# A change to a kernel

A Trainium2 kernel in raw Bass. Each change is traced through the code before it is run; then its result is given, and at the end why.

## The inputs

From the reference program:

~~~python
kernel_name = 'mk_adj_resnorm_d2_adj_r2_705a81'
~~~

The reference program's inputs, by name, type and shape:

~~~text
x: float32 [16, 512, 256]
adj: float32 [512, 512]
L0_gnn_weight: float32 [256, 256]
L0_gnn_bias: float32 [256]
L1_gnn_w_qkv: float32 [256, 768]
L1_gnn_w_proj: float32 [256, 256]
L1_gnn_b_proj: float32 [256]
L1_gnn_ln_gamma: float32 [256]
L1_gnn_ln_beta: float32 [256]
~~~

## The kernel

This version passes the check below. Parts that the changes do not touch are left out, as marked.

~~~python
import concourse.bass as bass
from concourse import mybir
from contextlib import ExitStack
def gcn_attention_resnorm_kernel(nc: bass.Bass, x, adj, w_gcn, b_gcn, w_qkv, w_proj, b_proj, ln_gamma, ln_beta, out):
    f32, f32r, bf16 = mybir.dt.float32, mybir.dt.float32r, mybir.dt.bfloat16
    ALU, ACT, AX = mybir.AluOpType, mybir.ActivationFunctionType, mybir.AxisListType
    B, N, D = x.shape
    P = 128
    T = N // P
    C = D // P
    HD = 32
    G = C
    J = P // HD
    H = G * J
    SCALE = float(HD) ** -0.5
    EPS = 1e-5
    NEG = -1e30
    KS = 3 * HD
    KC = KS + 2
    SLOTS = 16
    QUAD = J * T
    TILES = G * QUAD
    UNITS = TILES // 2
    ST_BANKS = 3
    MS_RING, PT_RING = 4, 4
    LN1_STEPS, LN2_STEPS = 12, 34
    LOADS = 3 * 16
    x_v = x.rearrange("b (t p) i -> b p t i", p=P)
    out_v = out.rearrange("b (t p) i -> b p t i", p=P)
    def minus(b, k):
        return b - k if isinstance(b, int) else (b[0], b[1] - k)
    def live(b):
        return not isinstance(b, int) or 0 <= b < B
    def parity(b):
        return (b if isinstance(b, int) else b[1]) % 2
    def index(b):
        return b if isinstance(b, int) else b[0] * 2 + b[1]
    def upto(per, b, k):
        return per * b + k if isinstance(b, int) else b[0] * (2 * per) + (per * b[1] + k)
    def clipped(per, b, k):
        return min(upto(per, b, k), per * B) if isinstance(b, int) else upto(per, b, k)
    def upto_parity(per, b, k):
        return per * (b // 2) + k if isinstance(b, int) else b[0] * per + (per * (b[1] // 2) + k)
    def wait(eng, sem, value):
        if not isinstance(value, int) or value > 0:
            eng.wait_ge(sem, value)
    with ExitStack() as ctx:
        def sb(name, shape, dt=f32):
            return ctx.enter_context(nc.sbuf_tensor(name, shape, dt))
        def sem(name):
            return ctx.enter_context(nc.semaphore(name))
        at_hi, at_lo = (sb(f"at_{p}", [P, T, N], f32r) for p in ("hi", "lo"))
        negmask = sb("negmask", [P, T, N], bf16)
        negmask_t = sb("negmask_t", [P, T, N], bf16)
        ident_b = sb("ident_b", [P, P], bf16)
        wg_hi, wg_lo = (sb(f"wg_{p}", [P, C, D], f32r) for p in ("hi", "lo"))
        wq_hi, wq_lo = (sb(f"wq_{p}", [P, C, 3 * D], f32r) for p in ("hi", "lo"))
        wp_hi, wp_lo = (sb(f"wp_{p}", [P, C, D], f32r) for p in ("hi", "lo"))
        ident = sb("ident", [P, P])
        gamma, beta = sb("gamma", [P, D]), sb("beta", [P, D])
        bias_g, bias_p = sb("bias_g", [P, D]), sb("bias_p", [P, D])
        x_raw = sb("x_raw", [P, 2, D])
        x_hi, x_lo = (sb(f"x_{p}", [P, T, D], f32r) for p in ("hi", "lo"))
        xb = sb("xb", [P, T, D])
# ... lines 65 to 72 left out
        pt = sb("pt", [P, PT_RING, 2, N])
        ot_hi, ot_lo = (sb(f"ot_{p}", [P, G, N], f32r) for p in ("hi", "lo"))
        o = sb("o", [P, T, D])
        res = sb("res", [P, T, D])
        neg_max = sb("neg_max", [P, 2, TILES])
        sums, ln_sums = sb("sums", [P, TILES]), sb("ln_sums", [P, TILES])
# ... lines 79 to 82 left out
        mean_var = [sb(f"mean_var{n}", [P, T, 2]) for n in range(3)]
        var_eps, root, rstd = ([sb(f"{s}{n}", [P, T]) for n in range(3)] for s in ("var_eps", "root", "rstd"))
        adj_raw = pt[:, 0:2, :, :].rearrange("p a b n -> p (a b) n")
        adj_row = pt[:, 2:4, :, :].rearrange("p a b n -> p (a b) n")
        wq_raw = y[:, :, :, :].rearrange("p a t d -> p (a t d)")[:, 0:C * 3 * D].rearrange("p (c d) -> p c d", c=C)
        yb_flat = yb[:, :, :, :].rearrange("p a t d -> p (a t) d")
        wg_raw, wp_raw = yb_flat[:, 0:C, :], yb_flat[:, C:2 * C, :]
        deg, deg_pos, deg_root, d_inv = (sums[:, n * T:(n + 1) * T] for n in range(4))
        ps = ctx.enter_context(nc.psum_tensor("ps", [P, 8, N], f32))
        ST, SA, AV, MISC = 0, 3, 5, 6
        adj_loaded, w_loaded, x_loaded, stored = (sem(n) for n in ("adj_loaded", "w_loaded", "x_loaded", "stored"))
        q_loaded, k_loaded = ([[sem(f"{n}_loaded{p}{g}") for g in range(G)] for p in range(2)] for n in "qk")
        c_loaded = [sem(f"c_loaded{g}") for g in range(G)]
        ident_made, ones_made, deg_step, root_made = (sem(n) for n in ("ident_made", "ones_made", "deg_step", "root_made"))
        adj_t_made, row_t_made, const_step, consts_made = (
            sem(n) for n in ("adj_t_made", "row_t_made", "const_step", "consts_made"))
        w_hi_set, w_lo_set = sem("w_hi_set"), sem("w_lo_set")
        z_sum, gcn_sum, yt_made, qk_sum, v_sum, proj_sum = (
            sem(n) for n in ("z_sum", "gcn_sum", "yt_made", "qk_sum", "v_sum", "proj_sum"))
        sa_made, ct_made, st_made, av_made = (sem(n) for n in ("sa_made", "ct_made", "st_made", "av_made"))
        z_hi_set, r_set, yt_hi_set, qk_hi_set, v_set, o_set = (
            sem(n) for n in ("z_hi_set", "r_set", "yt_hi_set", "qk_hi_set", "v_set", "o_set"))
# ... lines 105 to 107 left out
        x_hi_set, x_split, z_lo_set, yt_lo_set, qk_lo_set, ot_lo_set = (
            sem(n) for n in ("x_hi_set", "x_split", "z_lo_set", "yt_lo_set", "qk_lo_set", "ot_lo_set"))
# ... lines 110 to 113 left out
        def run(eng, step):
            for i in range(-2, 4):
                step(i)
            with eng.Fori(0, (B - 6) // 2) as r:
                step((r, 4))
                step((r, 5))
            for i in range(B - 2, B + 2):
                step(i)
        def ahead(eng, value):
            return value if isinstance(value, int) else eng.to_reg(value)
        def score_tile(k):
            return k // QUAD, k % QUAD // J, k % J
        def column(k):
            g, t, j = score_tile(k)
            return g * QUAD + j * T + t
        def misc_bank(number):
            return MISC + number % 2
        def st_bank(u, n):
            turn = 2 * u + n
            return ST + turn % ST_BANKS, max(h for h in range(turn - 2 * ST_BANKS, turn)
                                             if h % (2 * UNITS) % ST_BANKS == turn % ST_BANKS)
        def unit_of_slot(i, s):
            return (i, s - 12) if s >= 12 else (minus(i, 1), s + 4)
        def by_head(w):
            return w[:, :, 0:2 * D].rearrange("p c (g j d) -> p c g d j", j=J, d=HD)
        def as_stacked(w):
            return w[:, :, 0:2 * D].rearrange("p c (g d j) -> p c g d j", j=J, d=HD)
        weights = [(as_stacked(wq_hi)[:, c, g], as_stacked(wq_lo)[:, c, g], by_head(wq_raw)[:, c, g])
                   for c in range(C) for g in range(2 * G)] + [
                   (wq_hi[:, :, 2 * D:], wq_lo[:, :, 2 * D:], wq_raw[:, :, 2 * D:]),
                   (wp_hi[:, :, :], wp_lo[:, :, :], wp_raw)]
        @block.sync
        def _(sp):
            sp.dma_start(adj_raw, adj.rearrange("(t p) m -> p t m", p=P)).then_inc(adj_loaded, 16)
            sp.dma_start(wg_raw, w_gcn.rearrange("(c p) d -> p c d", p=P)).then_inc(w_loaded, 16)
            sp.dma_start(wp_raw, w_proj.rearrange("(c p) d -> p c d", p=P)).then_inc(w_loaded, 16)
            sp.dma_start(wq_raw, w_qkv.rearrange("(c p) d -> p c d", p=P)).then_inc(w_loaded, 16)
            for tile, row in ((bias_g, b_gcn), (bias_p, b_proj), (gamma, ln_gamma), (beta, ln_beta)):
                sp.dma_start(tile[:, :], row.partition_broadcast(P)).then_inc(w_loaded, 16)
            def load_x(b, h):
                if live(b):
                    free, biased = ahead(sp, upto(T, b, 2 * h)), ahead(sp, upto(2, b, h))
                    sp.wait_ge(adj_loaded, 16)
                    wait(sp, x_split, free)
                    wait(sp, xb_set, biased)
                    sp.dma_start(x_raw[:, :, :], x_v[index(b)][:, 2 * h:2 * h + 2, :]).then_inc(x_loaded, 16)
            def load_c(b, g):
                if live(b):
                    sp.wait_ge(c_rows_set, upto(G, b, g + 1))
                    for n in range(2):
                        row = q_stack[parity(b)][KS + n:KS + n + 1, g * J:(g + 1) * J, :]
                        sp.dma_start(row.rearrange("o j (t p) -> o (j t) p", p=P).bitcast(f32),
                                     c_rows[n * QUAD:(n + 1) * QUAD, :].bitcast(f32)).then_inc(c_loaded[g], 16)
            def load_stack(b, g, which):
                if live(b):
                    split = ahead(sp, upto(2 * G, b, 2 * g + which + 1))
                    free = ahead(sp, upto(2 * UNITS, minus(b, 2), (g + 1) * 2 * UNITS // G))
                    sp.wait_ge(qk_lo_set, split)
                    wait(sp, st_made, free)
                    stack = (q_stack, k_stack)[which][parity(b)]
                    done = (q_loaded, k_loaded)[which][parity(b)][g]
                    parts = ((stage_hi, stage_lo, stage_hi), (stage_hi, stage_hi, stage_lo))[which]
                    for n, part in enumerate(parts):
                        sp.dma_start(stack[n * HD:(n + 1) * HD, g * J:(g + 1) * J, :].bitcast(f32),
                                     part[:, which, :].bitcast(f32)).then_inc(done, 16)
            def store(b):
                if live(b):
                    given = ahead(sp, upto(T, b, T))
                    sp.wait_ge(adj_loaded, 16)
                    sp.wait_ge(res_set, given)
                    sp.dma_start(out_v[index(b)], res[:, :, :]).then_inc(stored, 16)
            def step(i):
                load_x(minus(i, -2), 0)
                load_c(minus(i, 1), 1)
                load_x(minus(i, -2), 1)
                load_stack(minus(i, -1), 0, 0)
                load_stack(minus(i, -1), 0, 1)
                load_c(i, 0)
                load_stack(minus(i, -1), 1, 0)
                load_stack(minus(i, -1), 1, 1)
                store(minus(i, 2))
            run(sp, step)
            sp.wait_ge(stored, 16 * B)
        @block.tensor
        def _(pe):
            def split_sum(dst, pairs):
                terms = [(a, b) for (ah, al), (bh, bl) in pairs for a, b in ((ah, bh), (al, bh), (ah, bl))]
                for n, (a, b) in enumerate(terms):
                    last = nc.tensor.matmul(dst, a, b, start=n == 0, stop=n == len(terms) - 1)
                return last
            pe.wait_ge(ident_made, 2)
            pe.wait_ge(adj_loaded, 16)
            for m in range(T):
                for t in range(T):
                    last = nc.tensor.transpose(ps[:, m, t * P:(t + 1) * P], adj_raw[:, t, m * P:(m + 1) * P], ident[:, :])
            last.then_inc(adj_t_made, 1)
            pe.wait_ge(const_step, T)
            for m in range(T):
                for t in range(T):
                    last = nc.tensor.transpose(ps[:, 4 + m, t * P:(t + 1) * P], adj_row[:, t, m * P:(m + 1) * P], ident[:, :])
            last.then_inc(row_t_made, 1)
            pe.wait_ge(consts_made, 1)
            pe.wait_ge(w_lo_set, len(weights))
            pe.wait_ge(ones_made, 2)
            def aggregate(b, c, half):
                if live(b):
                    if half == 0:
                        wait(pe, qk_lo_set, upto(2 * G, minus(b, 1), c + 1))
                    if c == 0:
                        pe.wait_ge(x_split, upto(T, b, 2 * half + 2))
                    cols = slice(c * P, (c + 1) * P)
                    terms = [(p, q) for t in (2 * half, 2 * half + 1)
                             for p, q in ((x_hi[:, t, cols], at_hi[:, t, :]), (x_lo[:, t, cols], at_hi[:, t, :]),
                                          (x_hi[:, t, cols], at_lo[:, t, :]))]
                    for n, (p, q) in enumerate(terms):
                        last = nc.tensor.matmul(ps[:, misc_bank(c), :], p, q, start=half == 0 and n == 0,
                                                stop=half == 1 and n == len(terms) - 1)
                    if half == 1:
                        last.then_inc(z_sum, 1)
            def gcn(b, t):
                if live(b):
                    h, n = t // 2, t % 2
                    if n == 0:
                        pe.wait_ge(z_lo_set, upto(C, b, C))
                        wait(pe, qk_lo_set, upto(2 * G, minus(b, 1), h + 3))
                    rows, dst = slice(t * P, (t + 1) * P), ps[:, misc_bank(h), n * D:(n + 1) * D]
                    last = split_sum(dst, [((z_hi[:, c, rows], z_lo[:, c, rows]), (wg_hi[:, c, :], wg_lo[:, c, :]))
                                           for c in range(C)])
                    if n == 1:
                        last.then_inc(gcn_sum, 1)
            def transpose_y(b, c):
                if live(b):
# ... lines 246 to 250 left out
                    for t in range(T):
                        last = nc.tensor.transpose(ps[:, misc_bank(c), t * P:(t + 1) * P],
                                                   y[:, parity(b), t, c * P:(c + 1) * P], ident[:, :])
                    last.then_inc(yt_made, 1)
            def queries_keys(b, g, which):
                if live(b):
                    if g == 0 and which == 0:
                        pe.wait_ge(yt_lo_set, upto(C, b, C))
                    if g:
                        pe.wait_ge(qk_lo_set, upto(2 * G, b, which + 1))
                        pe.wait_ge(z_lo_set, clipped(C, minus(b, -1), which + 1))
                    elif which:
                        wait(pe, o_set, upto(2, minus(b, 3), 2))
                    cols = slice(which * D + g * P, which * D + (g + 1) * P)
                    split_sum(ps[:, misc_bank(2 * g + which), :],
                              [((wq_hi[:, c, cols], wq_lo[:, c, cols]), (yt_hi[:, c, :], yt_lo[:, c, :]))
                               for c in range(C)]).then_inc(qk_sum, 1)
# ... lines 268 to 277 left out
            def project(b, h):
                if live(b):
# ... lines 280 to 288 left out
                    for n in range(2):
                        rows, dst = slice((2 * h + n) * P, (2 * h + n + 1) * P), ps[:, misc_bank(h), n * D:(n + 1) * D]
                        last = split_sum(dst, [((ot_hi[:, c, rows], ot_lo[:, c, rows]), (wp_hi[:, c, :], wp_lo[:, c, :]))
                                               for c in range(C)])
                    last.then_inc(proj_sum, 1)
            def wait_turn(b, turn):
                before = turn - 2
                if before == 4:
                    wait(pe, c_rows_set, upto(G, minus(b, 1), 2))
                elif before == 21:
                    wait(pe, c_rows_set, upto(G, b, 1))
                else:
                    tile = before if before < 4 else before - 1 if before < 21 else before - 2
                    value = upto(TILES, b, tile + 1)
                    wait(pe, row_max, min(value, TILES * B) if isinstance(value, int) else value)
            def score(b, k):
                if live(b):
                    g, t, j = score_tile(k)
                    if k % QUAD == 0:
                        pe.wait_ge(q_loaded[parity(b)][g], upto_parity(LOADS, b, LOADS))
                        pe.wait_ge(k_loaded[parity(b)][g], upto_parity(LOADS, b, LOADS))
                    turn = k if k < 4 else k + 1 if k < 20 else k + 2
                    wait_turn(b, turn)
                    nc.tensor.matmul(ps[:, SA + turn % 2, :], q_stack[parity(b)][0:KS, g * J + j, t * P:(t + 1) * P],
                                     k_stack[parity(b)][0:KS, g * J + j, :], start=True, stop=True).then_inc(sa_made, 1)
            def transpose_c(b, g):
                if live(b):
                    turn = (21, 4)[g]
                    pe.wait_ge(c_step, upto(3 * G, b, 3 * g + 3))
                    wait_turn(minus(b, -g), turn)
                    nc.tensor.transpose(ps[0:2 * QUAD, SA + turn % 2, 0:P],
                                        c_parts[:, g, :, :].rearrange("p h c -> p (h c)").bitcast(f32),
                                        ident[:, :]).then_inc(ct_made, 1)
            def score_t(b, u):
                if live(b):
# ... lines 324 to 345 left out
            def step(i):
                first, front, back = minus(i, -2), minus(i, -1), minus(i, 2)
                for s in range(SLOTS):
                    score_t(*unit_of_slot(i, s))
                    score(i, 2 * s)
                    score(i, 2 * s + 1)
                    if s % 2 == 1:
                        n = (s - 15) % 16 // 2
                        weigh(i if s == 15 else minus(i, 1), n // T, n % T)
                    if s == 0:
                        values(i, 1)
                    if s in (1, 4):
                        project(back, s // 4)
                    if s == 3:
                        transpose_y(front, 1)
                        transpose_y(front, 0)
                    if s in (5, 6):
                        queries_keys(front, 0, s - 5)
                    if 7 <= s < 11:
                        aggregate(first, (s - 7) // 2, (s - 7) % 2)
                    if s in (11, 12):
                        queries_keys(front, 1, s - 11)
                    if s in (13, 14):
                        gcn(first, 2 * s - 26)
                        gcn(first, 2 * s - 25)
                    if s == 15:
                        values(front, 0)
                    if s == 1:
                        transpose_c(minus(i, 1), 1)
                    if s == 9:
                        transpose_c(i, 0)
            run(pe, step)
        @block.scalar
        def _(act):
            act.wait_ge(deg_step, 3)
            nc.scalar.activation(deg_root[:, :], deg[:, :], ACT.Sqrt).then_inc(root_made, 1)
            nc.scalar.preload_act_table_set("natural_log_exp_and_others")
            act.wait_ge(w_loaded, 16 * 7)
            for hi, _, raw in weights:
                nc.scalar.activation(hi, raw, ACT.Copy).then_inc(w_hi_set, 1)
            act.wait_ge(w_lo_set, len(weights))
            def z_hi_part(b, c):
                if live(b):
                    act.wait_ge(z_sum, upto(C, b, c + 1))
                    nc.scalar.activation(z_hi[:, c, :], ps[:, misc_bank(c), :], ACT.Copy).then_inc(z_hi_set, 1)
            def yt_hi_part(b, c):
                if live(b):
                    act.wait_ge(yt_made, upto(C, b, C - c))
                    nc.scalar.activation(yt_hi[:, c, :], ps[:, misc_bank(c), :], ACT.Copy).then_inc(yt_hi_set, 1)
            def qk_hi(b, g, which):
                if live(b):
                    act.wait_ge(qk_sum, upto(2 * G, b, 2 * g + which + 1))
                    loaded = (q_loaded, k_loaded)[which]
                    if g:
                        act.wait_ge(loaded[parity(b)][0], upto_parity(LOADS, b, LOADS))
                    else:
                        wait(act, loaded[1 - parity(b)][G - 1], upto_parity(LOADS, minus(b, 1), LOADS))
                    nc.scalar.activation(stage_hi[:, which, :], ps[:, misc_bank(2 * g + which), :], ACT.Copy,
                                         scale=(SCALE, 1.0)[which]).then_inc(qk_hi_set, 1)
            def v_copy(b, h):
                if live(b):
                    act.wait_ge(v_sum, upto(2, b, h + 1))
                    nc.scalar.activation(v[:, parity(b), 2 * h:2 * h + 2, :], ps[:, misc_bank(h), :], ACT.Copy).then_inc(v_set, 1)
            def ot_round(b, g):
                if live(b):
                    act.wait_ge(av_made, upto(G * T, b, (g + 1) * T))
                    wait(act, proj_sum, upto(2, b, 0))
                    nc.scalar.activation(ot_hi[:, g, :], ps[:, AV, :], ACT.Copy).then_inc(ot_hi_set, 1)
            def exp_t(b, u):
                if live(b):
                    for n in range(2):
                        act.wait_ge(st_made, upto(2 * UNITS, b, 2 * u + n + 1))
                        if n == 0:
                            wait(act, av_made, upto(G * T, b, (u - PT_RING) // 2 + 1))
                        nc.scalar.activation(pt[:, u % PT_RING, n, :], ps[:, st_bank(u, n)[0], :],
                                             ACT.Exp).then_inc(p_exp, 1)
            def exp_row(b, k):
                if live(b):
                    act.wait_ge(row_max, upto(TILES, b, k + 1))
                    col = slice(column(k), column(k) + 1)
                    nc.scalar.activation(neg_s[:, k % MS_RING, :], neg_s[:, k % MS_RING, :], ACT.Exp, bias=neg_max[:, parity(b), col],
                                         scale=-1.0, accum_out=sums[:, col]).then_inc(row_exp, 1)
            def ln_sum(b, g):
                if live(b):
                    act.wait_ge(row_exp, upto(TILES, b, (g + 1) * QUAD))
                    cols = slice(g * QUAD, (g + 1) * QUAD)
                    nc.scalar.activation(ln_sums[:, cols], sums[:, cols], ACT.Ln).then_inc(ln_sum_set, 1)
# ... lines 433 to 441 left out
            def step(i):
                first, front, last, back = minus(i, -2), minus(i, -1), minus(i, 1), minus(i, 2)
                for s in range(SLOTS):
                    exp_row(i if s else last, (2 * s - 2) % TILES)
                    if s in (0, 1):
                        v_copy(i, s)
                    if s == 4:
                        yt_hi_part(front, 1)
                        yt_hi_part(front, 0)
                    if s in (6, 7, 12, 13):
                        qk_hi(front, s // 12, s % 6)
                    if s in (6, 14):
                        ot_round(last, (s - 6) // 8)
                    exp_row(i if s else last, (2 * s - 1) % TILES)
                    if s in (9, 11):
                        z_hi_part(first, (s - 9) // 2)
                    if s == 1:
                        inverse_root(front, 0)
                    if s == 6:
                        inverse_root(back, 1)
                    if s == 14:
                        inverse_root(back, 2)
                    exp_t(*unit_of_slot(i, s))
                    if s == 0:
                        ln_sum(last, 1)
                    if s == 8:
                        ln_sum(i, 0)
            run(act, step)
        @block.vector
        def _(dve):
            deg_n, const_n = [0], [0]
            def deg_link(ins):
                deg_n[0] += 1
                ins.then_inc(deg_step, 1)
                dve.wait_ge(deg_step, deg_n[0])
            dve.wait_ge(adj_loaded, 16)
            deg_link(nc.vector.reduce_sum(d_inv[:, :], adj_raw, axis=AX.X))
            deg_link(nc.vector.tensor_scalar(deg_pos[:, :], d_inv[:, :], 0.0, None, ALU.is_gt))
            deg_link(nc.vector.tensor_scalar_max(deg[:, :], d_inv[:, :], 1e-30))
            nc.vector.tensor_scalar(negmask[:, :, :], adj_raw, 0.0, NEG, ALU.is_equal, ALU.mult)
            dve.wait_ge(root_made, 1)
            deg_link(nc.vector.reciprocal(d_inv[:, :], deg_root[:, :]))
            deg_link(nc.vector.tensor_tensor(deg_root[:, :], d_inv[:, :], d_inv[:, :], ALU.mult))
            deg_link(nc.vector.scalar_tensor_tensor(deg_root[:, :], deg_root[:, :], -0.5, deg[:, :], ALU.mult, ALU.mult))
            deg_link(nc.vector.scalar_tensor_tensor(d_inv[:, :], deg_root[:, :], 1.5, d_inv[:, :], ALU.add, ALU.mult))
            deg_link(nc.vector.tensor_tensor(d_inv[:, :], d_inv[:, :], deg_pos[:, :], ALU.mult))
            for t in range(T):
                nc.vector.tensor_scalar(adj_row[:, t, :], adj_raw[:, t, :], d_inv[:, t:t + 1], None,
                                        ALU.mult).then_inc(const_step, 1)
            const_n[0] = T
            dve.wait_ge(w_loaded, 16 * 7)
            nc.vector.tensor_copy(wg_hi[:, :, :], wg_raw).then_inc(const_step, 1)
            const_n[0] += 1
            dve.wait_ge(const_step, const_n[0])
            nc.vector.tensor_tensor(wg_lo[:, :, :], wg_raw, wg_hi[:, :, :].bitcast(f32), ALU.subtract)
            dve.wait_ge(ident_made, 2)
            nc.vector.tensor_copy(ident_b[:, :], ident[:, :])
            dve.wait_ge(adj_t_made, 1)
            nc.vector.tensor_scalar(negmask_t[:, :, :], ps[:, 0:4, :], 0.0, NEG, ALU.is_equal, ALU.mult)
            dve.wait_ge(row_t_made, 1)
            for m in range(T):
                nc.vector.tensor_scalar(at_hi[:, m, :], ps[:, 4 + m, :], d_inv[:, m:m + 1], None,
                                        ALU.mult).then_inc(const_step, 1)
                const_n[0] += 1
                dve.wait_ge(const_step, const_n[0])
                made = nc.vector.scalar_tensor_tensor(at_lo[:, m, :], ps[:, 4 + m, :], d_inv[:, m:m + 1],
                                                      at_hi[:, m, :].bitcast(f32), ALU.mult, ALU.subtract)
            made.then_inc(consts_made, 1)
            def split_x(b, t):
                if live(b):
                    if t == 0:
                        wait(dve, gcn_sum, upto(2, b, 0))
                    if t % 2 == 0:
                        dve.wait_ge(x_loaded, upto(32, b, 8 * t + 16))
                    raw = x_raw[:, t % 2, :]
                    nc.vector.tensor_copy(x_hi[:, t, :], raw).then_inc(x_hi_set, 1)
                    dve.wait_ge(x_hi_set, upto(T, b, t + 1))
                    nc.vector.tensor_tensor(x_lo[:, t, :], raw, x_hi[:, t, :].bitcast(f32),
                                            ALU.subtract).then_inc(x_split, 1)
            def r_add(b, h):
                if live(b):
                    dve.wait_ge(gcn_sum, upto(2, b, h + 1))
                    dve.wait_ge(xb_set, upto(2, b, h + 1))
                    wait(dve, yb_set, upto(2, minus(b, 2), h + 1))
                    tiles = slice(2 * h, 2 * h + 2)
                    nc.vector.tensor_tensor(y[:, parity(b), tiles, :].rearrange("p t d -> p (t d)"), ps[:, misc_bank(h), :],
                                            xb[:, tiles, :].rearrange("p t d -> p (t d)"), ALU.add).then_inc(r_set, 1)
            def o_add(b, h):
                if live(b):
                    dve.wait_ge(proj_sum, upto(2, b, h + 1))
                    wait(dve, ln2_step, upto(LN2_STEPS, minus(b, 1), 21))
                    tiles = slice(2 * h, 2 * h + 2)
                    nc.vector.tensor_tensor(o[:, tiles, :], ps[:, misc_bank(h), :].rearrange("p (t d) -> p t d", d=D),
                                            bias_p[:, :].unsqueeze(1).to_broadcast([P, 2, D]), ALU.add).then_inc(o_set, 1)
            def remainder(lo, hi, bank):
                return nc.vector.tensor_tensor(lo, ps[:, bank, :], hi.bitcast(f32), ALU.subtract)
            def z_lo_part(b, c):
                if live(b):
                    dve.wait_ge(z_hi_set, upto(C, b, c + 1))
                    remainder(z_lo[:, c, :], z_hi[:, c, :], misc_bank(c)).then_inc(z_lo_set, 1)
            def yt_lo_part(b, c):
                if live(b):
                    dve.wait_ge(yt_hi_set, upto(C, b, C - c))
                    remainder(yt_lo[:, c, :], yt_hi[:, c, :], misc_bank(c)).then_inc(yt_lo_set, 1)
            def qk_lo(b, g, which):
                if live(b):
                    dve.wait_ge(qk_hi_set, upto(2 * G, b, 2 * g + which + 1))
                    nc.vector.scalar_tensor_tensor(stage_lo[:, which, :], ps[:, misc_bank(2 * g + which), :], (SCALE, 1.0)[which],
                                                   stage_hi[:, which, :].bitcast(f32), ALU.mult,
                                                   ALU.subtract).then_inc(qk_lo_set, 1)
            def ot_lo_part(b, g):
                if live(b):
                    dve.wait_ge(ot_hi_set, upto(G, b, g + 1))
                    remainder(ot_lo[:, g, :], ot_hi[:, g, :], AV).then_inc(ot_lo_set, 1)
# ... lines 556 to 566 left out
            def c_row_copy(b, g):
                if live(b):
                    dve.wait_ge(ct_made, upto(G, b, g + 1))
                    wait(dve, c_loaded[1 - g], upto(32, b, 32 * g))
                    turn = (21, 4)[g]
                    nc.vector.tensor_copy(c_rows[:, :], ps[0:2 * QUAD, SA + turn % 2, 0:P]).then_inc(c_rows_set, 1)
# ... lines 573 to 583 left out
            def tile_stats(n, chain, src, tiles):
                for t in tiles:
                    nc.vector.bn_stats(stats[n][:, t, :], src[:, t, :]).then_inc(chain, 1)
# ... lines 587 to 604 left out
            def ln1_stats(b, h):
                if live(b):
                    dve.wait_ge(r_set, upto(2, b, h + 1))
                    tile_stats(0, ln1_step, y[:, parity(b), :, :], (2 * h, 2 * h + 1))
                    if h == 1:
                        finish_stats(0, ln1_step, LN1_STEPS, b, T)
            def ln1_finish(b):
                if live(b):
                    newton(0, ln1_step, LN1_STEPS, b, 9, ln1_root, upto(2, b, 2))
                    for t in range(T):
                        tile = y[:, parity(b), t, :]
                        nc.vector.tensor_scalar(tile, tile, mean_var[0][:, t, 0:1], rstd[0][:, t:t + 1], ALU.subtract,
                                                ALU.mult).then_inc(y_set, 1)
            def ln2_stats(b, h):
                if live(b):
                    dve.wait_ge(o_set, upto(2, b, h + 1))
                    tile_stats(1, ln2_step, o[:, :, :], (2 * h, 2 * h + 1))
                    if h == 1:
                        finish_stats(1, ln2_step, LN2_STEPS, b, T)
            def ln2_rstd(b):
                if live(b):
                    newton(1, ln2_step, LN2_STEPS, b, 9, ln2_root, upto(4, b, 2))
# ... lines 627 to 639 left out
            def ln2_residual(b, h):
                if live(b):
                    dve.wait_ge(ln2_step, upto(LN2_STEPS, b, 16 + 5 * h))
                    dve.wait_ge(yb_set, upto(2, b, h + 1))
                    tiles = slice(2 * h, 2 * h + 2)
                    nc.vector.tensor_tensor(res[:, tiles, :], res[:, tiles, :], yb[:, parity(b), tiles, :],
                                            ALU.add).then_inc(ln2_step, 1)
            def ln3_stats(b):
                if live(b):
                    dve.wait_ge(ln2_step, upto(LN2_STEPS, b, 22))
                    tile_stats(2, ln2_step, res[:, :, :], range(T))
                    finish_stats(2, ln2_step, LN2_STEPS, b, 22 + T)
            def ln3_finish(b):
                if live(b):
                    newton(2, ln2_step, LN2_STEPS, b, 31, ln2_root, upto(4, b, 4))
                    for t in range(T):
                        nc.vector.tensor_scalar(res[:, t, :], res[:, t, :], mean_var[2][:, t, 0:1], rstd[2][:, t:t + 1],
                                                ALU.subtract, ALU.mult).then_inc(res_set, 1)
            def step(i):
                first, front, last, back = minus(i, -2), minus(i, -1), minus(i, 1), minus(i, 2)
                for s in range(SLOTS):
                    if s in (2, 5):
                        o_add(back, s // 5)
                    if s in (14, 15):
                        r_add(first, s - 14)
                    if s == 4:
                        yt_lo_part(front, 1)
                        yt_lo_part(front, 0)
                    if s in (6, 7, 12, 13):
                        qk_lo(front, s // 12, s % 6)
                    if s == 1:
                        c_column(last, 1)
                    if s == 9:
                        c_column(i, 0)
                    if s == 2:
                        c_row_copy(last, 1)
                    if s == 10:
                        c_row_copy(i, 0)
                    if s in (6, 14):
                        ot_lo_part(last, (s - 6) // 8)
                    mask_and_max(i, 2 * s)
                    mask_and_max(i, 2 * s + 1)
                    if s in (9, 11):
                        z_lo_part(first, (s - 9) // 2)
                    if s in (15, 0):
                        ln1_stats(first if s else front, s // 15 ^ 1)
                    if s == 2:
                        ln1_finish(front)
                    if s in (3, 5):
                        ln2_stats(back, s // 4)
                    if s == 7:
                        ln2_rstd(back)
                    if s in (8, 10):
                        ln2_add(back, s // 2 - 4)
                    if s in (9, 11):
                        ln2_residual(back, s // 2 - 4)
                    if s == 13:
                        ln3_stats(back)
                    if s == 15:
                        ln3_finish(back)
                    if s in (1, 3, 5, 6):
                        split_x(minus(i, -2), (1, 3, 5, 6).index(s))
            run(dve, step)
        @block.gpsimd
        def _(pool):
            nc.gpsimd.memset(ident[:, :], 0.0).then_inc(ident_made, 1)
            pool.wait_ge(ident_made, 1)
            nc.gpsimd.affine_select(out=ident[:, :], in_=ident[:, :], compare_op=ALU.not_equal, fill=1.0, base=0,
                                    pattern=[[-1, P]], channel_multiplier=1).then_inc(ident_made, 1)
            pool.wait_ge(ident_made, 2)
            for n in range(2):
                wait(pool, ones_made, n)
                nc.gpsimd.memset(k_stack[n][KS:KC, :, :].bitcast(f32), 1.0).then_inc(ones_made, 1)
            pool.wait_ge(ones_made, 2)
            for n, (hi, lo, raw) in enumerate(weights):
                pool.wait_ge(w_hi_set, n + 1)
                nc.gpsimd.tensor_tensor(lo, raw, hi.bitcast(f32), ALU.subtract).then_inc(w_lo_set, 1)
            pool.wait_ge(consts_made, 1)
            pool.wait_ge(w_loaded, 16 * 7)
            def add_bias(b, h):
                if live(b):
                    pool.wait_ge(x_loaded, upto(32, b, 16 * h + 16))
                    wait(pool, r_set, upto(2, minus(b, 1), h + 1))
                    nc.gpsimd.tensor_tensor(xb[:, 2 * h:2 * h + 2, :], x_raw[:, :, :],
                                            bias_g[:, :].unsqueeze(1).to_broadcast([P, 2, D]), ALU.add).then_inc(xb_set, 1)
            def add_beta(b, h):
                if live(b):
                    if h == 0:
                        pool.wait_ge(y_set, upto(T, b, T))
                    wait(pool, ln2_step, upto(LN2_STEPS, minus(b, 2), 17 + 5 * h))
                    tiles = slice(2 * h, 2 * h + 2)
                    nc.gpsimd.tensor_tensor(yb[:, parity(b), tiles, :], y[:, parity(b), tiles, :],
                                            beta[:, :].unsqueeze(1).to_broadcast([P, 2, D]), ALU.add).then_inc(yb_set, 1)
            def step(i):
                first = minus(i, -2)
                for s in range(SLOTS):
                    if s in (1, 6):
                        add_bias(first, s // 6)
                    if s in (10, 12):
                        add_beta(i, s // 2 - 5)
            run(pool, step)
_INS = ['x', 'adj', 'L0_gnn_weight', 'L0_gnn_bias', 'L1_gnn_w_qkv', 'L1_gnn_w_proj', 'L1_gnn_b_proj',
        'L1_gnn_ln_gamma', 'L1_gnn_ln_beta']
def kernel(**inputs):
# ... lines 744 to 749 left out
    for name in _INS:
        a = _np.ascontiguousarray(inputs[name])
        arrays[f"in_{name}"] = a
        args.append(nc.dram_tensor(f"in_{name}", a.shape, _mybir.dt.from_np(a.dtype), kind="ExternalInput").ap())
    shape = arrays["in_x"].shape
    args.append(nc.dram_tensor("out_0", shape, _mybir.dt.float32, kind="ExternalOutput").ap())
# ... lines 756 to 759 left out
~~~

## The check

Each version is built for the chip and then run in the instruction-level simulator with its race detector on. The run must end, and the outputs must be finite and agree with the reference within bounds. A version can fail by a data race, a semaphore race, a deadlock, NaN or inf, wrong values, a read of memory that it has not written, or a refusal by the build. The simulator fills memory that was never written with NaN and refuses most reads of bytes that still belong to an earlier tile.

## Change 1, to the kernel above

~~~diff
--- before.py
+++ after.py
@@ -83,19 +83,19 @@
         mean_var = [sb(f"mean_var{n}", [P, T, 2]) for n in range(3)]
         var_eps, root, rstd = ([sb(f"{s}{n}", [P, T]) for n in range(3)] for s in ("var_eps", "root", "rstd"))
         adj_raw = pt[:, 0:2, :, :].rearrange("p a b n -> p (a b) n")
-        adj_row = pt[:, 2:4, :, :].rearrange("p a b n -> p (a b) n")
         wq_raw = y[:, :, :, :].rearrange("p a t d -> p (a t d)")[:, 0:C * 3 * D].rearrange("p (c d) -> p c d", c=C)
         yb_flat = yb[:, :, :, :].rearrange("p a t d -> p (a t) d")
         wg_raw, wp_raw = yb_flat[:, 0:C, :], yb_flat[:, C:2 * C, :]
-        deg, deg_pos, deg_root, d_inv = (sums[:, n * T:(n + 1) * T] for n in range(4))
+        d_inv = sb("d_inv", [P, T])
+        deg, deg_pos, deg_root = (sums[:, n * T:(n + 1) * T] for n in range(3))
         ps = ctx.enter_context(nc.psum_tensor("ps", [P, 8, N], f32))
         ST, SA, AV, MISC = 0, 3, 5, 6
         adj_loaded, w_loaded, x_loaded, stored = (sem(n) for n in ("adj_loaded", "w_loaded", "x_loaded", "stored"))
         q_loaded, k_loaded = ([[sem(f"{n}_loaded{p}{g}") for g in range(G)] for p in range(2)] for n in "qk")
         c_loaded = [sem(f"c_loaded{g}") for g in range(G)]
         ident_made, ones_made, deg_step, root_made = (sem(n) for n in ("ident_made", "ones_made", "deg_step", "root_made"))
-        adj_t_made, row_t_made, const_step, consts_made = (
-            sem(n) for n in ("adj_t_made", "row_t_made", "const_step", "consts_made"))
+        adj_t_made, at_hi_set, at_set, consts_made = (
+            sem(n) for n in ("adj_t_made", "at_hi_set", "at_set", "consts_made"))
         w_hi_set, w_lo_set = sem("w_hi_set"), sem("w_lo_set")
         z_sum, gcn_sum, yt_made, qk_sum, v_sum, proj_sum = (
             sem(n) for n in ("z_sum", "gcn_sum", "yt_made", "qk_sum", "v_sum", "proj_sum"))
@@ -119,6 +119,8 @@
                 step((r, 5))
             for i in range(B - 2, B + 2):
                 step(i)
+        def first_step(i):
+            return isinstance(i, int) and i == -2
         def ahead(eng, value):
             return value if isinstance(value, int) else eng.to_reg(value)
         def score_tile(k):
@@ -138,13 +140,16 @@
             return w[:, :, 0:2 * D].rearrange("p c (g j d) -> p c g d j", j=J, d=HD)
         def as_stacked(w):
             return w[:, :, 0:2 * D].rearrange("p c (g d j) -> p c g d j", j=J, d=HD)
-        weights = [(as_stacked(wq_hi)[:, c, g], as_stacked(wq_lo)[:, c, g], by_head(wq_raw)[:, c, g])
+        weights = [(wg_hi[:, :, :], wg_lo[:, :, :], wg_raw)] + [(as_stacked(wq_hi)[:, c, g], as_stacked(wq_lo)[:, c, g], by_head(wq_raw)[:, c, g])
                    for c in range(C) for g in range(2 * G)] + [
                    (wq_hi[:, :, 2 * D:], wq_lo[:, :, 2 * D:], wq_raw[:, :, 2 * D:]),
                    (wp_hi[:, :, :], wp_lo[:, :, :], wp_raw)]
         @block.sync
         def _(sp):
-            sp.dma_start(adj_raw, adj.rearrange("(t p) m -> p t m", p=P)).then_inc(adj_loaded, 16)
+            for h in range(2):
+                tiles = slice(2 * h, 2 * h + 2)
+                sp.dma_start(adj_raw[:, tiles, :], adj.rearrange("(t p) m -> p t m", p=P)[:, tiles, :]).then_inc(adj_loaded, 16)
+            sp.dma_start(x_raw[:, :, :], x_v[0][:, 0:2, :]).then_inc(x_loaded, 16)
             sp.dma_start(wg_raw, w_gcn.rearrange("(c p) d -> p c d", p=P)).then_inc(w_loaded, 16)
             sp.dma_start(wp_raw, w_proj.rearrange("(c p) d -> p c d", p=P)).then_inc(w_loaded, 16)
             sp.dma_start(wq_raw, w_qkv.rearrange("(c p) d -> p c d", p=P)).then_inc(w_loaded, 16)
@@ -153,7 +158,7 @@
             def load_x(b, h):
                 if live(b):
                     free, biased = ahead(sp, upto(T, b, 2 * h)), ahead(sp, upto(2, b, h))
-                    sp.wait_ge(adj_loaded, 16)
+                    sp.wait_ge(adj_loaded, 32)
                     wait(sp, x_split, free)
                     wait(sp, xb_set, biased)
                     sp.dma_start(x_raw[:, :, :], x_v[index(b)][:, 2 * h:2 * h + 2, :]).then_inc(x_loaded, 16)
@@ -179,11 +184,12 @@
             def store(b):
                 if live(b):
                     given = ahead(sp, upto(T, b, T))
-                    sp.wait_ge(adj_loaded, 16)
+                    sp.wait_ge(adj_loaded, 32)
                     sp.wait_ge(res_set, given)
                     sp.dma_start(out_v[index(b)], res[:, :, :]).then_inc(stored, 16)
             def step(i):
-                load_x(minus(i, -2), 0)
+                if not first_step(i):
+                    load_x(minus(i, -2), 0)
                 load_c(minus(i, 1), 1)
                 load_x(minus(i, -2), 1)
                 load_stack(minus(i, -1), 0, 0)
@@ -202,25 +208,20 @@
                     last = nc.tensor.matmul(dst, a, b, start=n == 0, stop=n == len(terms) - 1)
                 return last
             pe.wait_ge(ident_made, 2)
-            pe.wait_ge(adj_loaded, 16)
-            for m in range(T):
-                for t in range(T):
-                    last = nc.tensor.transpose(ps[:, m, t * P:(t + 1) * P], adj_raw[:, t, m * P:(m + 1) * P], ident[:, :])
-            last.then_inc(adj_t_made, 1)
-            pe.wait_ge(const_step, T)
-            for m in range(T):
-                for t in range(T):
-                    last = nc.tensor.transpose(ps[:, 4 + m, t * P:(t + 1) * P], adj_row[:, t, m * P:(m + 1) * P], ident[:, :])
-            last.then_inc(row_t_made, 1)
-            pe.wait_ge(consts_made, 1)
-            pe.wait_ge(w_lo_set, len(weights))
+            for h in range(2):
+                pe.wait_ge(adj_loaded, 16 * h + 16)
+                for m in range(T):
+                    for t in range(2 * h, 2 * h + 2):
+                        last = nc.tensor.transpose(ps[:, m, t * P:(t + 1) * P], adj_raw[:, t, m * P:(m + 1) * P], ident[:, :])
+                    if h == 1:
+                        last.then_inc(adj_t_made, 1)
             pe.wait_ge(ones_made, 2)
             def aggregate(b, c, half):
                 if live(b):
                     if half == 0:
                         wait(pe, qk_lo_set, upto(2 * G, minus(b, 1), c + 1))
-                    if c == 0:
-                        pe.wait_ge(x_split, upto(T, b, 2 * half + 2))
+                    pe.wait_ge(at_set, 2 * half + 2)
+                    pe.wait_ge(x_split, upto(T, b, 2 * half + 2))
                     cols = slice(c * P, (c + 1) * P)
                     terms = [(p, q) for t in (2 * half, 2 * half + 1)
                              for p, q in ((x_hi[:, t, cols], at_hi[:, t, :]), (x_lo[:, t, cols], at_hi[:, t, :]),
@@ -234,6 +235,7 @@
                 if live(b):
                     h, n = t // 2, t % 2
                     if n == 0:
+                        pe.wait_ge(w_lo_set, len(weights))
                         pe.wait_ge(z_lo_set, upto(C, b, C))
                         wait(pe, qk_lo_set, upto(2 * G, minus(b, 1), h + 3))
                     rows, dst = slice(t * P, (t + 1) * P), ps[:, misc_bank(h), n * D:(n + 1) * D]
@@ -305,6 +307,7 @@
                 if live(b):
                     g, t, j = score_tile(k)
                     if k % QUAD == 0:
+                        pe.wait_ge(consts_made, 1)
                         pe.wait_ge(q_loaded[parity(b)][g], upto_parity(LOADS, b, LOADS))
                         pe.wait_ge(k_loaded[parity(b)][g], upto_parity(LOADS, b, LOADS))
                     turn = k if k < 4 else k + 1 if k < 20 else k + 2
@@ -362,7 +365,8 @@
                     if s in (5, 6):
                         queries_keys(front, 0, s - 5)
                     if 7 <= s < 11:
-                        aggregate(first, (s - 7) // 2, (s - 7) % 2)
+                        c, half = ((s - 7) % 2, (s - 7) // 2) if first_step(i) else ((s - 7) // 2, (s - 7) % 2)
+                        aggregate(first, c, half)
                     if s in (11, 12):
                         queries_keys(front, 1, s - 11)
                     if s in (13, 14):
@@ -377,13 +381,19 @@
             run(pe, step)
         @block.scalar
         def _(act):
-            act.wait_ge(deg_step, 3)
+            def at_hi_part(m):
+                act.wait_ge(adj_t_made, m + 1)
+                nc.scalar.activation(at_hi[:, m, :], ps[:, m, :], ACT.Copy).then_inc(at_hi_set, 1)
+            at_hi_part(0)
+            at_hi_part(1)
+            act.wait_ge(deg_step, 4)
             nc.scalar.activation(deg_root[:, :], deg[:, :], ACT.Sqrt).then_inc(root_made, 1)
+            at_hi_part(2)
+            at_hi_part(3)
             nc.scalar.preload_act_table_set("natural_log_exp_and_others")
             act.wait_ge(w_loaded, 16 * 7)
             for hi, _, raw in weights:
                 nc.scalar.activation(hi, raw, ACT.Copy).then_inc(w_hi_set, 1)
-            act.wait_ge(w_lo_set, len(weights))
             def z_hi_part(b, c):
                 if live(b):
                     act.wait_ge(z_sum, upto(C, b, c + 1))
@@ -469,44 +479,34 @@
             run(act, step)
         @block.vector
         def _(dve):
-            deg_n, const_n = [0], [0]
+            deg_n = [0]
             def deg_link(ins):
                 deg_n[0] += 1
                 ins.then_inc(deg_step, 1)
                 dve.wait_ge(deg_step, deg_n[0])
-            dve.wait_ge(adj_loaded, 16)
-            deg_link(nc.vector.reduce_sum(d_inv[:, :], adj_raw, axis=AX.X))
+            def at_lo_part(m):
+                dve.wait_ge(at_hi_set, m + 1)
+                nc.vector.tensor_tensor(at_lo[:, m, :], ps[:, m, :], at_hi[:, m, :].bitcast(f32),
+                                        ALU.subtract).then_inc(at_set, 1)
+            def make_masks():
+                nc.vector.tensor_scalar(negmask[:, :, :], adj_raw, 0.0, NEG, ALU.is_equal, ALU.mult)
+                dve.wait_ge(ident_made, 2)
+                nc.vector.tensor_copy(ident_b[:, :], ident[:, :])
+                nc.vector.tensor_scalar(negmask_t[:, :, :], ps[:, 0:4, :], 0.0, NEG, ALU.is_equal,
+                                        ALU.mult).then_inc(consts_made, 1)
+            for h in range(2):
+                dve.wait_ge(adj_loaded, 16 * h + 16)
+                tiles = slice(2 * h, 2 * h + 2)
+                deg_link(nc.vector.reduce_sum(d_inv[:, tiles], adj_raw[:, tiles, :], axis=AX.X))
             deg_link(nc.vector.tensor_scalar(deg_pos[:, :], d_inv[:, :], 0.0, None, ALU.is_gt))
             deg_link(nc.vector.tensor_scalar_max(deg[:, :], d_inv[:, :], 1e-30))
-            nc.vector.tensor_scalar(negmask[:, :, :], adj_raw, 0.0, NEG, ALU.is_equal, ALU.mult)
+            at_lo_part(0)
             dve.wait_ge(root_made, 1)
             deg_link(nc.vector.reciprocal(d_inv[:, :], deg_root[:, :]))
             deg_link(nc.vector.tensor_tensor(deg_root[:, :], d_inv[:, :], d_inv[:, :], ALU.mult))
             deg_link(nc.vector.scalar_tensor_tensor(deg_root[:, :], deg_root[:, :], -0.5, deg[:, :], ALU.mult, ALU.mult))
             deg_link(nc.vector.scalar_tensor_tensor(d_inv[:, :], deg_root[:, :], 1.5, d_inv[:, :], ALU.add, ALU.mult))
             deg_link(nc.vector.tensor_tensor(d_inv[:, :], d_inv[:, :], deg_pos[:, :], ALU.mult))
-            for t in range(T):
-                nc.vector.tensor_scalar(adj_row[:, t, :], adj_raw[:, t, :], d_inv[:, t:t + 1], None,
-                                        ALU.mult).then_inc(const_step, 1)
-            const_n[0] = T
-            dve.wait_ge(w_loaded, 16 * 7)
-            nc.vector.tensor_copy(wg_hi[:, :, :], wg_raw).then_inc(const_step, 1)
-            const_n[0] += 1
-            dve.wait_ge(const_step, const_n[0])
-            nc.vector.tensor_tensor(wg_lo[:, :, :], wg_raw, wg_hi[:, :, :].bitcast(f32), ALU.subtract)
-            dve.wait_ge(ident_made, 2)
-            nc.vector.tensor_copy(ident_b[:, :], ident[:, :])
-            dve.wait_ge(adj_t_made, 1)
-            nc.vector.tensor_scalar(negmask_t[:, :, :], ps[:, 0:4, :], 0.0, NEG, ALU.is_equal, ALU.mult)
-            dve.wait_ge(row_t_made, 1)
-            for m in range(T):
-                nc.vector.tensor_scalar(at_hi[:, m, :], ps[:, 4 + m, :], d_inv[:, m:m + 1], None,
-                                        ALU.mult).then_inc(const_step, 1)
-                const_n[0] += 1
-                dve.wait_ge(const_step, const_n[0])
-                made = nc.vector.scalar_tensor_tensor(at_lo[:, m, :], ps[:, 4 + m, :], d_inv[:, m:m + 1],
-                                                      at_hi[:, m, :].bitcast(f32), ALU.mult, ALU.subtract)
-            made.then_inc(consts_made, 1)
             def split_x(b, t):
                 if live(b):
                     if t == 0:
@@ -514,18 +514,20 @@
                     if t % 2 == 0:
                         dve.wait_ge(x_loaded, upto(32, b, 8 * t + 16))
                     raw = x_raw[:, t % 2, :]
-                    nc.vector.tensor_copy(x_hi[:, t, :], raw).then_inc(x_hi_set, 1)
+                    nc.vector.tensor_scalar(x_hi[:, t, :], raw, d_inv[:, t:t + 1], None, ALU.mult).then_inc(x_hi_set, 1)
                     dve.wait_ge(x_hi_set, upto(T, b, t + 1))
-                    nc.vector.tensor_tensor(x_lo[:, t, :], raw, x_hi[:, t, :].bitcast(f32),
-                                            ALU.subtract).then_inc(x_split, 1)
+                    nc.vector.scalar_tensor_tensor(x_lo[:, t, :], raw, d_inv[:, t:t + 1], x_hi[:, t, :].bitcast(f32),
+                                                   ALU.mult, ALU.subtract).then_inc(x_split, 1)
             def r_add(b, h):
                 if live(b):
                     dve.wait_ge(gcn_sum, upto(2, b, h + 1))
                     dve.wait_ge(xb_set, upto(2, b, h + 1))
                     wait(dve, yb_set, upto(2, minus(b, 2), h + 1))
-                    tiles = slice(2 * h, 2 * h + 2)
-                    nc.vector.tensor_tensor(y[:, parity(b), tiles, :].rearrange("p t d -> p (t d)"), ps[:, misc_bank(h), :],
-                                            xb[:, tiles, :].rearrange("p t d -> p (t d)"), ALU.add).then_inc(r_set, 1)
+                    for n in range(2):
+                        t = 2 * h + n
+                        last = nc.vector.scalar_tensor_tensor(y[:, parity(b), t, :], ps[:, misc_bank(h), n * D:(n + 1) * D],
+                                                              d_inv[:, t:t + 1], xb[:, t, :], ALU.mult, ALU.add)
+                    last.then_inc(r_set, 1)
             def o_add(b, h):
                 if live(b):
                     dve.wait_ge(proj_sum, upto(2, b, h + 1))
@@ -697,8 +699,14 @@
                         ln3_stats(back)
                     if s == 15:
                         ln3_finish(back)
-                    if s in (1, 3, 5, 6):
+                    if s in (1, 3, 5, 6) and not (first_step(i) and s < 5):
                         split_x(minus(i, -2), (1, 3, 5, 6).index(s))
+                    if s == 6 and first_step(i):
+                        make_masks()
+            for t in range(2):
+                split_x(0, t)
+            for m in range(1, T):
+                at_lo_part(m)
             run(dve, step)
         @block.gpsimd
         def _(pool):
~~~

### Trace

1. The diff, hunk by hunk.
- `adj_row` goes. `d_inv` becomes its own `[P, T]` SBUF tensor. `deg`, `deg_pos` and `deg_root` stay in `sums` columns 0 to 11.
- Semaphores `row_t_made` and `const_step` go; `at_hi_set` and `at_set` arrive.
- `first_step(i)` is true only for integer -2.
- `weights` gains `wg` in front, so its length goes from 10 to 11.
- SP: adj is loaded in two DMAs on `adj_loaded`, and x half 0 of batch 0 is loaded in the prelude. `load_x` and `store` wait for 32, and step -2 skips `load_x(.., 0)`.
- PE: transposes go to banks 0 to 3 in two halves with `adj_t_made` per bank. The waits on `const_step`, `consts_made` and `w_lo_set` leave the prelude. `aggregate` waits on `at_set` and `x_split`, `gcn` on `w_lo_set`, `score` on `consts_made`. Aggregation order changes in the first step.
- ACT: `at_hi_part` copies banks 0 to 3; the wait on `w_lo_set` goes.
- DVE: `at_lo_part`, `make_masks`, two reductions, `split_x` scaled by `d_inv`, and `r_add` as two fused operations. `make_masks` runs in step -2 at s == 6, and `split_x(0, 0)`, `split_x(0, 1)` run before `run`.
- No hunk touches the Pool block.

2. Space: `d_inv` adds T * 4 = 16 bytes per partition, with N = 512 (T = 4) and D = 256 (C = 2) implied by the bank shapes and `QUAD`. Growth is small.

3. Does the degree chain count correctly? Links: two reductions give 1 and 2, `is_gt` 3, `max` 4. ACT's `act.wait_ge(deg_step, 4)` covers `deg`. DVE's `at_lo_part(0)` needs `at_hi_set` 1, which ACT gives before its wait on `deg_step`. Then `root_made` arrives. Every later `d_inv` link waits on its own increment, so the same-engine read-after-write cases are guarded. No cycle here.

4. PSUM banks in the prelude. PE increments `adj_t_made` after the last transpose into bank m. ACT reads bank m after m + 1, and DVE reads it after `at_hi_set` m + 1. When ACT reads bank 0, PE writes bank 1 or later. `make_masks` reads banks 0 to 3 after DVE has waited for `at_hi_set` 4, so ACT is finished with them. Aggregation writes banks 6 and 7. `score` at k == 0 waits for `consts_made`, and reuse of banks 3 and 4 comes after it. Orders hold in the printed lines; `score_t` is partly left out, but its first live unit is at s = 12 of step 0, after `score(0, 0)` on the PE queue.

5. Do the two adj DMAs make a bad partial wait? Both increment `adj_loaded` by 16 with no wait between them, and PE and DVE use `wait_ge(adj_loaded, 16 * h + 16)`. At h = 0 the wait for 16 can be met by a mixture: for example 10 engine completions of the first DMA and 6 of the second. The Trainium skill's DMA page says two in-flight DMAs sharing one semaphore can let such a wait pass before the first has landed, and that completion is not FIFO per issuing engine. So a real hazard exists on some schedules. Whether the simulator's detector reports it depends on how it models one queue's DMAs, which the printed lines do not show. It stands as possible.

6. First x loads. The prelude DMA gives `x_loaded` = 16. DVE's `split_x(0, 0)` waits for `upto(32, 0, 16)` = 16 and passes; `split_x(0, 1)` has no load wait. After both, `x_split` = 2. `at_lo_part(1..3)` bring `at_set` to 4. DVE enters `run` at step -2.

7. SP in step -2: `load_x(0, 0)` is skipped, `load_c(-3, 1)` is dead. `load_x(0, 1)` computes `free = upto(4, 0, 2)` = 2 and `biased = upto(2, 0, 1)` = 1. It waits for `adj_loaded` 32, `x_split` 2 and `xb_set` 1 before overwriting `x_raw`. The first two are met. Who gives `xb_set` 1? Only `add_bias(0, 0)` on Pool, in step -2 at s == 1.

8. Pool before its `run`: ident, the `k_stack` memsets, then 11 subtractions gated by `w_hi_set`. ACT supplies those after its last `at_hi_part` and `w_loaded` 112; seven DMAs still increment `w_loaded` (three weights and four rows), so this is met. Then comes the unchanged line `pool.wait_ge(consts_made, 1)`. Pool cannot reach `add_bias(0, 0)` until `consts_made` is 1.

9. Who increments `consts_made`? Only the `negmask_t` instruction inside `make_masks`, called by `if s == 6 and first_step(i)`. On DVE in step -2: at s = 1 and 3, `split_x` is suppressed. At s = 5, `(1, 3, 5, 6).index(5)` = 2, so `split_x(0, 2)` runs and, with t % 2 == 0, waits for `x_loaded >= upto(32, 0, 32)` = 32. Other calls before that point have batch -4 to -1 and are dead, except calls on `first` = 0, which begin at s = 9.

10. Can `x_loaded` reach 32 otherwise? It stands at 16. The next increment is `load_x(0, 1)`, which needs `xb_set` 1, which needs Pool past `consts_made` 1, which needs `make_masks` at s = 6, which lies after DVE's wait at s = 5. The cycle is closed: DVE waits for SP, SP for Pool, Pool for DVE. In the earlier version DVE raised `consts_made` before `run`, so this was not a cycle.

11. Do the other engines break it? PE runs `aggregate(0, 0, 0)` and `aggregate(0, 1, 0)` with `at_set` 2 and `x_split` 2, then `aggregate(0, 0, 1)` waits for `x_split` 4, which DVE cannot give. ACT waits for `z_sum` 1 at s = 9, given only after half 1. Neither increments `consts_made`, `xb_set` or `x_loaded`. Nothing frees the cycle.

12. Remaining new operands: `split_x` takes a `[P, 1]` fp32 scalar from SBUF; `r_add` takes one tensor from PSUM (`misc_bank(h)`) and one from SBUF, so there is one PSUM input. `at_hi_part` reads PSUM and writes SBUF. The algebra is consistent: `d_inv` on source rows of x, and on result rows in `r_add`.

13. Weighing. The cycle of steps 7 to 10 is certain on every schedule and comes before any output. The shared `adj_loaded` of step 5 is met earlier but is a hazard of schedule, dependent on how completions interleave. The forecast is a hang, with a semaphore race as the second possibility.

Verdict before the run: it deadlocks (chance of passing: 2 in 100).

### Result

The version failed with a semaphore race.

~~~text
SemaphoreRace: DVE (I-5572) waits for semaphore $100 adj_loaded >= 16, which can be met by SP (I-52) (incremented it to 16) and also by SP (I-53) (incremented it to 32): on hardware the wait may pass after either.
~~~

## Trying a fix

Step 5 names it: I-52 and I-53 are the two adj DMAs on `adj_loaded` ($100), and DVE's wait for 16 (I-5572) admits completions of either. Each half needs its own semaphore. The separate cycle of steps 7 to 10 is cut at Pool's stale `consts_made` wait.

~~~diff
--- before.py
+++ after.py
@@ -91,5 +91,6 @@
         ps = ctx.enter_context(nc.psum_tensor("ps", [P, 8, N], f32))
         ST, SA, AV, MISC = 0, 3, 5, 6
-        adj_loaded, w_loaded, x_loaded, stored = (sem(n) for n in ("adj_loaded", "w_loaded", "x_loaded", "stored"))
+        adj_loaded = [sem(f"adj_loaded{h}") for h in range(2)]
+        w_loaded, x_loaded, stored = (sem(n) for n in ("w_loaded", "x_loaded", "stored"))
         q_loaded, k_loaded = ([[sem(f"{n}_loaded{p}{g}") for g in range(G)] for p in range(2)] for n in "qk")
         c_loaded = [sem(f"c_loaded{g}") for g in range(G)]
@@ -149,5 +150,5 @@
             for h in range(2):
                 tiles = slice(2 * h, 2 * h + 2)
-                sp.dma_start(adj_raw[:, tiles, :], adj.rearrange("(t p) m -> p t m", p=P)[:, tiles, :]).then_inc(adj_loaded, 16)
+                sp.dma_start(adj_raw[:, tiles, :], adj.rearrange("(t p) m -> p t m", p=P)[:, tiles, :]).then_inc(adj_loaded[h], 16)
             sp.dma_start(x_raw[:, :, :], x_v[0][:, 0:2, :]).then_inc(x_loaded, 16)
             sp.dma_start(wg_raw, w_gcn.rearrange("(c p) d -> p c d", p=P)).then_inc(w_loaded, 16)
@@ -159,5 +160,5 @@
                 if live(b):
                     free, biased = ahead(sp, upto(T, b, 2 * h)), ahead(sp, upto(2, b, h))
-                    sp.wait_ge(adj_loaded, 32)
+                    sp.wait_ge(adj_loaded[1], 16)
                     wait(sp, x_split, free)
                     wait(sp, xb_set, biased)
@@ -185,5 +186,5 @@
                 if live(b):
                     given = ahead(sp, upto(T, b, T))
-                    sp.wait_ge(adj_loaded, 32)
+                    sp.wait_ge(adj_loaded[1], 16)
                     sp.wait_ge(res_set, given)
                     sp.dma_start(out_v[index(b)], res[:, :, :]).then_inc(stored, 16)
@@ -210,5 +211,5 @@
             pe.wait_ge(ident_made, 2)
             for h in range(2):
-                pe.wait_ge(adj_loaded, 16 * h + 16)
+                pe.wait_ge(adj_loaded[h], 16)
                 for m in range(T):
                     for t in range(2 * h, 2 * h + 2):
@@ -496,5 +497,5 @@
                                         ALU.mult).then_inc(consts_made, 1)
             for h in range(2):
-                dve.wait_ge(adj_loaded, 16 * h + 16)
+                dve.wait_ge(adj_loaded[h], 16)
                 tiles = slice(2 * h, 2 * h + 2)
                 deg_link(nc.vector.reduce_sum(d_inv[:, tiles], adj_raw[:, tiles, :], axis=AX.X))
@@ -723,5 +724,4 @@
                 pool.wait_ge(w_hi_set, n + 1)
                 nc.gpsimd.tensor_tensor(lo, raw, hi.bitcast(f32), ALU.subtract).then_inc(w_lo_set, 1)
-            pool.wait_ge(consts_made, 1)
             pool.wait_ge(w_loaded, 16 * 7)
             def add_bias(b, h):
~~~

Each adjacency semaphore now has one DMA, so 16 means that its half has landed. Without the `consts_made` wait, Pool reaches `add_bias(0, 0)`, `xb_set` frees `load_x(0, 1)`, and DVE reaches `make_masks`. Reuse of the raw weight space stays ordered, because `gcn` waits for `w_lo_set` before `gcn_sum` frees `r_add`. One semaphore is added. The main risk is an alias or a wait in the left-out lines that relied on a removed prelude wait. Chance of passing: 84 in 100.

The patched version passed the check.

The run confirms the combined patch under the check; it was not run on a chip. The patch cures the race: each half of `adj` has a semaphore of its own, and the split load is kept. No order is added between the halves. Removing Pool's `consts_made` wait also cuts the cycle of steps 7 to 10, but no run tested that hunk alone, and no run showed the hang. The loads and stores now wait for the second half only; the first is ordered before them through DVE's waits.

## Why change 1 failed

The rule that decides the case is behind the message: a wait for at least a count is a race when it can also be met by an increment that it did not count and that is ordered neither after the wait nor after the increments that it counted. Two DMAs in flight that share a semaphore meet this when a wait asks for less than their total. PE's h = 0 wait has the same form as DVE's.

Before the change one DMA loaded the whole adjacency, so 16 on `adj_loaded` could only mean that it had landed. `w_loaded` shares seven DMAs, but its waits ask for the full 112.

On the chip, with a mixture of completions such as step 5 gives, the sum or the transposes could read stale `adj_raw`, so a chip run would be exposed to real harm.

The trace in hindsight. Step 5 found the pair and the right mechanism, but closed with "It stands as possible", and step 13 ranked it below the hang because it "is a hazard of schedule". The check runs a race detector and counts a semaphore race as a failure. Such a verdict needs only that the second DMA's increment is ordered neither after the wait nor after the first DMA's increment. It does not need an unlucky interleaving in the run. This wait is also DVE's first, ahead of the cycle at s == 5.

The cycle of steps 7 to 10 follows from the printed lines, but was not run to.

Step 4 holds: the masks read banks 0 to 3, `score` writes banks 3 and 4 only after its wait on `consts_made`, and `score_t`, on banks 0 to 2, comes later on the PE queue.

To carry over. When one DMA is split into two on the same semaphore, treat a wait for the first alone as a semaphore race for the detector, unless the second's increment is ordered after that wait or after the first's increment. Rank it ahead of a hang that lies later in the program.
